# A change to a kernel

A Trainium2 kernel in raw Bass. Each change is traced through the code before it is run; then its result is given, and at the end why.

## The inputs

The reference program's inputs, by name, type and shape:

~~~text
L0_attn_hidden_states: float32 [4, 1024, 512]
L0_attn_Wq: float32 [512, 512]
L0_attn_Wk: float32 [512, 512]
L0_attn_Wv: float32 [512, 512]
L0_attn_Wo: float32 [512, 512]
L0_attn_bank_weights: float32 [16, 4]
L0_attn_memories: float32 [4, 16, 32, 32]
L0_attn_memory_norms: float32 [4, 16, 32]
L0_ffn_w_gate: float32 [512, 2048]
L0_ffn_w_up: float32 [512, 2048]
L0_ffn_w_down: float32 [2048, 512]
L0_c: float32 [4, 512]
L0_wmod: float32 [512, 3072]
~~~

## The kernel

This version passes the check below. Parts that the changes do not touch are left out, as marked.

~~~python
from contextlib import ExitStack
import concourse.bass as bass
from concourse import mybir
F32 = mybir.dt.float32
F32R = mybir.dt.float32r
BF16 = mybir.dt.bfloat16
ALU = mybir.AluOpType
ACT = mybir.ActivationFunctionType
AX_X = mybir.AxisListType.X
P = 128
D = 512
T = 512
S = T // P
SLOTS = 2
K = D // P
B = 4
NB = 4
DH = 32
HG = P // DH
J = 4
CH = 512
LN_EPS = 1e-5
NORM_EPS = 1e-6
X_RING = 3
SA, CA, GA, SB, CB, GB = range(6)
def adaln_kernel(nc, x, wqT, woT, bank_w, mem_hd, norm_hd, w_gate, w_up, w_down, cT, wmod, out):
    tokens = x.shape[0]
    NT = tokens // T
    TB = NT // B
# ... lines 30 to 33 left out
    x1_dram = nc.dram_tensor("x1_scratch", (tokens, D), F32, kind="Internal").ap()
    acc_dram = nc.dram_tensor("acc_scratch", (tokens, D), F32, kind="Internal").ap()
    h2_dram = nc.dram_tensor("h2T_scratch", (NT, P, K * T), F32, kind="Internal").ap()
    gate_dram = nc.dram_tensor("gates_scratch", (2, B, D), F32, kind="Internal").ap()
    def tiled(dram):
        return dram.rearrange("(t p s) d -> t p s d", p=P, s=S)
    x_t, x1_t, acc_t, out_t = tiled(x), tiled(x1_dram), tiled(acc_dram), tiled(out)
    with ExitStack() as ctx:
        def sem(name):
            return ctx.enter_context(nc.semaphore(name))
        bank = [ctx.enter_context(nc.psum_tensor(f"bank{i}", [P, 512], F32)) for i in range(8)]
        w_raw = ctx.enter_context(nc.sbuf_tensor("w_raw", [P, K * CH], F32))
        with ExitStack() as phase_a:
            def sba(name, shape, dt=F32):
                return phase_a.enter_context(nc.sbuf_tensor(name, shape, dt))
            wq_hi = sba("wq_hi", [P, K, D], F32R)
            wq_lo = sba("wq_lo", [P, K, D], F32R)
            h1_hi = sba("h1_hi", [P, K, T], F32R)
            h1_lo = sba("h1_lo", [P, K, T], F32R)
            xn1 = sba("xn1", [P, S, D])
            h1_full = sba("h1_full", [P, 2, T])
            exp_q = sba("exp_q", [P, 2, T])
            x_ring = sba("x_ring", [P, X_RING, S, D])
# ... lines 57 to 62 left out
            with ExitStack() as setup_only:
                wmod_sb = setup_only.enter_context(nc.sbuf_tensor("wmod_sb", [P, 2, K, D], F32))
            banks_r = [banks_r0, sba("banks_r1", [P, K, NB, P])]
# ... lines 66 to 68 left out
            attn_scaled = sba("attn_scaled", [P, D])
            wo_hi = sba("wo_hi", [P, K, D], F32R)
            wo_lo = sba("wo_lo", [P, K, D], F32R)
            ga_all = sba("ga_all", [P, B, D])
            mem_raw = sba("mem_raw", [P, K, NB, DH])
            xn2 = sba("xn2", [P, S, D])
            h2_full = sba("h2_full", [P, K, T])
            ident = sba("ident", [P, P])
            ones = sba("ones", [P, P])
            norm_raw = sba("norm_raw", [P, K, NB])
            norm_bd = sba("norm_bd", [P, K, NB, HG])
            bank_sb = sba("bank_sb", [P, K * HG, NB])
            bank_red = sba("bank_red", [P, K * HG])
            active_sum = sba("active_sum", [P, NB])
            bank_gate = sba("bank_gate", [P, K, NB, HG])
            inv_norm = sba("inv_norm", [P, 2, K * NB * HG])
            cT_sb = sba("cT_sb", [P, K, B])
# ... lines 86 to 91 stand in the diff
            ln_sd = sba("ln_sd", [P, 2, S])
            ln_rstd = sba("ln_rstd", [P, 2, S])
            ln_shift = sba("ln_shift", [P, 2, S])
        def sbb(name, shape, dt=F32):
            return ctx.enter_context(nc.sbuf_tensor(name, shape, dt))
        def in_halves(name, shape):
            return [sbb(f"{name}_hi", shape, F32R), sbb(f"{name}_lo", shape, F32R)]
        gate_w, up_w, down_w = [None] * SLOTS, [None] * SLOTS, [None] * SLOTS
        gate_w[0] = in_halves("gate_w0", [P, K, J, P])
        up_w[0] = in_halves("up_w0", [P, K, J, P])
        h2_raw = sbb("h2_raw", [P, K, T])
        h2_hi = sbb("h2_hi", [P, K, T], F32R)
        h2_lo = sbb("h2_lo", [P, K, T], F32R)
        over_x1 = sbb("over_x1", [P, 2, S, D])
# ... lines 106 to 108 left out
        pair_hi = sbb("pair_hi", [P, 2, T])
        pair_lo = sbb("pair_lo", [P, 2, T])
        first_wins = sbb("first_wins", [P, 2, T], BF16)
        both_of = sbb("both_of", [P, 2, T], BF16)
        one_each = sbb("one_each", [P, 1, T], BF16)
        keep = sbb("keep", [P, J, T], BF16)
        hs_hi = sbb("hs_hi", [P, J, T], F32R)
        hs_lo = sbb("hs_lo", [P, J, T], F32R)
        y = over_x1[:, 0]
        over_x1_rest = over_x1[:, 1]
        gb_row = over_x1_rest[:, 0]
        ffn_scaled = over_x1_rest[:, 1:3]
        gate_w[1] = in_halves("gate_w1", [P, K, J, P])
# ... lines 122 to 135 stand in the diff
        var_done, sd_done, rstd_done, shift_done = (
            [sem(f"{name}{i + 1}") for i in range(2)] for name in ("var_done", "sd_done", "rstd_done", "shift_done"))
        xn1_done, t1_done, h1_full_done, h1_hi_done, h1_lo_done = map(sem, (
            "xn1_done", "t1_done", "h1_full_done", "h1_hi_done", "h1_lo_done"))
        q_done, exp_done, neg_done, sigma_done, sigma_hi_done, sigma_lo_done = map(sem, (
            "q_done", "exp_done", "neg_done", "sigma_done", "sigma_hi_done", "sigma_lo_done"))
        norm_done, clip_done, recip_done, r_done = map(sem, ("norm_done", "clip_done", "recip_done", "r_done"))
        banks_done, banks_r_done, half_sum_done, comb_done = map(sem, (
            "banks_done", "banks_r_done", "half_sum_done", "comb_done"))
        combT_done, combT_hi_done, combT_lo_done = map(sem, ("combT_done", "combT_hi_done", "combT_lo_done"))
        wo_done, attn_scaled_done, x1_done = map(sem, ("wo_done", "attn_scaled_done", "x1_done"))
        xn2_done, t2_done, h2_full_done = map(sem, ("xn2_done", "t2_done", "h2_full_done"))
        w_in = [sem(f"w_in{i}") for i in range(3 * CHUNKS)]
        w_hi_done, w_lo_dve, w_lo_pool = map(sem, ("w_hi_done", "w_lo_dve", "w_lo_pool"))
        h2_in, h2_hi_done, h2_lo_done = map(sem, ("h2_in", "h2_hi_done", "h2_lo_done"))
        gate_done, up_done, silu_done, h_done, abs_done = map(sem, (
            "gate_done", "up_done", "silu_done", "h_done", "abs_done"))
        mask_step, kept_done, hs_hi_done, hs_lo_done, down_done = map(sem, (
            "mask_step", "kept_done", "hs_hi_done", "hs_lo_done", "down_done"))
        y_in, y_scaled, y_done, y_out = map(sem, ("y_in", "y_scaled", "y_done", "y_out"))
# ... lines 156 to 169 left out
        SPLITS = [(0, 0), (0, 1), (1, 0), (1, 1), (0, 2), (1, 2),
                  (2, 0), (2, 1), (3, 0), (3, 1), (2, 2), (3, 2)]
        RANK = {cm: i for i, cm in enumerate(SPLITS)}
        DVE_SPLITS = 4
        def w_lo_wait(eng, cm):
            if RANK[cm] < DVE_SPLITS:
                eng.wait_ge(w_lo_dve, RANK[cm] + 1)
            else:
                eng.wait_ge(w_lo_pool, RANK[cm] + 1 - DVE_SPLITS)
        def place(t):
            return (t + 1) % X_RING
        @block.sync
        def _(sp):
# ... lines 183 to 210 stand in the diff
            def store_h2(t):
                sp.wait_ge(h2_full_done, 4 * t + 4)
                sp.dma_start(h2_dram[t].rearrange("p (k n) -> p k n", k=K), h2_full[:]).then_inc(h2_out, 16)
            def load_w(cm):
                sp.dma_start(w_stage(*cm), w_dram(*cm)).then_inc(w_in[RANK[cm]], 16)
            for t in range(1, NT):
                if t == NT - 1:
                    sp.wait_ge(sigma_done, 4 * NT)
                    sp.wait_ge(x1_out, 16 * (t - 1))
                    sp.dma_start(h2_raw[:], h2_dram[0].rearrange("p (k n) -> p k n", k=K)).then_inc(h2_in, 16)
                store_x1(t - 1)
                if t + 2 < NT:
                    sp.wait_ge(xn2_done, 4 * t)
                    sp.wait_ge(x1_out, 16 * t)
                    sp.dma_start(x_ring[:, place(t + 2)], x_t[t + 2]).then_inc(x_in[place(t + 2)], 16)
# ... lines 226 to 279 left out
            load_y(acc_t, 0)
            with sp.Fori(NT + 1, NT2 - 1) as t:
                sp.wait_ge(h2_lo_done, 4 * t + 4)
                sp.dma_start(h2_raw[:], h2_dram[t - NT + 1].rearrange("p (k n) -> p k n", k=K)).then_inc(h2_in, 16)
                store_y(out_t, t - NT - 1, t - 1)
                load_y(acc_t, t - NT)
            t = NT2 - 1
            store_y(out_t, NT - 2, t - 1)
            load_y(acc_t, NT - 1)
            store_y(out_t, NT - 1, t)
        @block.gpsimd
        def _(pool):
            nc.gpsimd.memset(ident[:], 0.0).then_inc(ident_zero, 1)
# ... lines 293 to 300 stand in the diff
                    nc.gpsimd.tensor_tensor(sigma_lo[:, g], sigma[:, g], sigma_hi[:, g].bitcast(F32),
                                            ALU.subtract).then_inc(sigma_lo_done, 1)
            def h2_low(t2):
                for k in range(K):
                    pool.wait_ge(h2_hi_done, 4 * t2 + k + 1)
                    nc.gpsimd.tensor_tensor(h2_lo[:, k], h2_raw[:, k], h2_hi[:, k].bitcast(F32),
                                            ALU.subtract).then_inc(h2_lo_done, 1)
            def tile(t, first=False, last=False):
                for s in range(S):
                    u = 4 * t + s
                    r = banks_r[s % 2]
                    pool.wait_ge(banks_r_done, 4 * u + 4)
                    nc.gpsimd.tensor_tensor(r[:, :, 0:2], r[:, :, 0:2], r[:, :, 2:4],
                                            ALU.add).then_inc(half_sum_done, 1)
                    pool.wait_ge(half_sum_done, u + 1)
                    if not (first and s == 0):
                        pool.wait_ge(combT_done, u)
                    nc.gpsimd.tensor_tensor(combined[:], r[:, :, 0], r[:, :, 1],
                                            ALU.add).then_inc(comb_done, 1)
                    if last and s == 1:
                        h2_low(0)
# ... lines 322 to 327 stand in the diff
            tile(NT - 1, last=True)
            def split_w(cm):
                hi, lo, raw = w_split_views(*cm)
                pool.wait_ge(w_hi_done, RANK[cm] + 1)
                nc.gpsimd.tensor_tensor(lo[:], raw, hi[:].bitcast(F32), ALU.subtract).then_inc(w_lo_pool, 1)
            def hs_low(n):
                for j in range(J):
                    pool.wait_ge(hs_hi_done, 4 * n + j + 1)
                    nc.gpsimd.tensor_tensor(hs_lo[:, j], h_abs[:, j], hs_hi[:, j].bitcast(F32),
                                            ALU.subtract).then_inc(hs_lo_done, 1)
            def tile_b(t2, last=False):
                hs_low(2 * t2 - 1)
                hs_low(2 * t2)
# ... lines 341 to 367 left out
        def _(act):
            act.wait_ge(small_in, 16)
            nc.scalar.activation(silu_c[:], cT_sb[:], ACT.Silu).then_inc(silu_c_ready, 1)
            def normalize(t, which, dst, done):
                act.wait_ge(shift_done[which], t + 1)
                for s in range(S):
                    nc.scalar.activation(dst[:, s], x_ring[:, place(t), s], ACT.Identity,
                                         bias=ln_shift[:, which, s:s + 1],
                                         scale=ln_rstd[:, which, s:s + 1]).then_inc(done, 1)
            def ln_sqrt(t, which):
                act.wait_ge(var_done[which], t + 1)
                nc.scalar.activation(ln_sd[:, which], ln_var[:, which], ACT.Sqrt).then_inc(sd_done[which], 1)
            def h1_split(t, first=False):
                def full(k):
# ... lines 382 to 385 left out
                    nc.scalar.activation(h1_full[:, k % 2], bank[6 + k % 2][:], ACT.Identity,
                                         bias=mods[:, 0, k, bass.ds(b, 1)] if not first else mods[:, 0, k, 0:1],
                                         scale=mods[:, 1, k, bass.ds(b, 1)] if not first else mods[:, 1, k, 0:1]
                                         ).then_inc(h1_full_done, 1)
                def hi(k):
                    act.wait_ge(h1_full_done, 4 * t + k + 1)
                    nc.scalar.activation(h1_hi[:, k], h1_full[:, k % 2], ACT.Copy).then_inc(h1_hi_done, 1)
# ... lines 393 to 402 left out
            def h2_affine(t, first=False, blocks=range(K)):
                b = t // TB
                for k in blocks:
# ... lines 406 to 408 left out
                    nc.scalar.activation(h2_full[:, k], bank[6 + k % 2][:], ACT.Identity,
                                         bias=mods[:, 2, k, bass.ds(b, 1)],
                                         scale=mods[:, 3, k, bass.ds(b, 1)]).then_inc(h2_full_done, 1)
            def sigma_exp(t, g, first=False):
                act.wait_ge(q_done, 4 * t + g + 1)
                if not (first and g < 2):
                    act.wait_ge(sigma_done, 4 * t + g - 1)
                nc.scalar.activation(exp_q[:, g % 2], bank[g][:], ACT.Relu, scale=-1.0).then_inc(neg_done, 1)
                act.wait_ge(neg_done, 4 * t + g + 1)
                nc.scalar.activation(exp_q[:, g % 2], exp_q[:, g % 2], ACT.Exp, scale=-1.0).then_inc(exp_done, 1)
            def sigma_high(t, g):
                act.wait_ge(sigma_done, 4 * t + g + 1)
                nc.scalar.activation(sigma_hi[:, g], sigma[:, g], ACT.Copy).then_inc(sigma_hi_done, 1)
            def sigma_all(t, first=False, between=lambda: None):
                sigma_exp(t, 0, first)
                between()
                sigma_exp(t, 1, first)
                sigma_high(t, 0)
                sigma_exp(t, 2)
                sigma_high(t, 1)
                sigma_exp(t, 3)
                sigma_high(t, 2)
                sigma_high(t, 3)
            def combT_high(u, par, warm=True):
                act.wait_ge(combT_done, u + 1)
                if warm:
# ... lines 435 to 454 stand in the diff
                    def transposed():
                        if not (first and s == 0):
                            combT_high(u - 1, (s - 1) % 2, warm=not (first and s <= 2))
                    if s == 0:
                        transposed()
# ... lines 460 to 465 stand in the diff
                            ln_sqrt(t - 1, 1)
                    if s == 2:
                        if not last:
                            h1_split(t + 1)
                        transposed()
                        if not first:
                            normalize(t - 1, 1, xn2, xn2_done)
                    if s == 3:
                        if not first:
                            h2_affine(t - 1, blocks=(0, 1))
                        transposed()
                    if last and s == 0:
# ... lines 478 to 487 left out
                else:
                    sigma_all(t + 1, between=h2_rest)
            def split_w(cm):
                hi, _, raw = w_split_views(*cm)
                act.wait_ge(w_in[RANK[cm]], 16)
                nc.scalar.activation(hi[:], raw, ACT.Copy).then_inc(w_hi_done, 1)
            def h2_high(t2):
                act.wait_ge(h2_in, 16 * (t2 + 1))
                for k in range(K):
                    nc.scalar.activation(h2_hi[:, k], h2_raw[:, k], ACT.Copy).then_inc(h2_hi_done, 1)
            tile(0, first=True)
            act.wait_ge(wa_lo, 1)
            act.wait_ge(mods_ready, 2)
# ... lines 501 to 504 left out
            def hs_high(n, first=False):
                if not first:
                    act.wait_ge(down_done, 4 * n)
                for j in range(J):
                    act.wait_ge(kept_done, 4 * n + j + 1)
                    nc.scalar.activation(hs_hi[:, j], h_abs[:, j], ACT.Copy).then_inc(hs_hi_done, 1)
            def silu(n, j, first=False):
# ... lines 512 to 514 left out
                nc.scalar.activation(silu_g[:, j % 2], bank[2 * (j % 2)][:], ACT.Silu).then_inc(silu_done, 1)
            def absolute(n, cc, j, first=False):
# ... lines 517 to 519 left out
                nc.scalar.activation(h_abs[:, j], h_act[:, cc, j], ACT.Abs).then_inc(abs_done, 1)
# ... lines 521 to 539 left out
            ln_sqrt(last_tile, 1)
            silu(0, 1, first=True)
            normalize(last_tile, 1, xn2, xn2_done)
# ... lines 543 to 585 left out
        def _(dve):
            chain = [0]
            def link(ins):
                chain[0] += 1
                ins.then_inc(setup_dve, 1)
                dve.wait_ge(setup_dve, chain[0])
            def ln_stats(t, which, s, done):
                nc.vector.bn_stats(ln_raw[:, which, s], x_ring[:, place(t), s]).then_inc(done, 1)
# ... lines 594 to 597 left out
            def ln_variance(which):
                ins = nc.vector.tensor_scalar(ln_var[:, which], ln_mv[:, which, :, 1], LN_EPS, None, ALU.add)
                ins.then_inc(var_done[which], 1)
            def ln_scalars(t, which):
                dve.wait_ge(sd_done[which], t + 1)
                nc.vector.reciprocal(ln_rstd[:, which], ln_sd[:, which]).then_inc(rstd_done[which], 1)
                dve.wait_ge(rstd_done[which], t + 1)
                nc.vector.scalar_tensor_tensor(out=ln_shift[:, which], in0=ln_mv[:, which, :, 0], scalar=-1.0,
                                               in1=ln_rstd[:, which], op0=ALU.mult,
                                               op1=ALU.mult).then_inc(shift_done[which], 1)
            def h1_low(t, blocks=range(K)):
                for k in blocks:
                    dve.wait_ge(h1_hi_done, 4 * t + k + 1)
                    nc.vector.tensor_tensor(h1_lo[:, k], h1_full[:, k % 2], h1_hi[:, k].bitcast(F32),
                                            ALU.subtract).then_inc(h1_lo_done, 1)
            def sigma_of(t, g):
                dve.wait_ge(exp_done, 4 * t + g + 1)
                nc.vector.scalar_tensor_tensor(out=sigma[:, g], in0=bank[g][:], scalar=0.0, in1=exp_q[:, g % 2],
                                               op0=ALU.max, op1=ALU.add).then_inc(sigma_done, 1)
            nc.vector.memset(ones[:], 1.0).then_inc(consts_ready, 1)
            nc.vector.memset(xn2[:], 0.0)
            link(nc.vector.memset(norm_bd[:], 0.0))
            dve.wait_ge(x_in[place(0)], 16)
            for s in range(S):
                ln_stats(0, 0, s, bn1_done)
# ... lines 623 to 636 stand in the diff
                for k in range(K):
# ... lines 638 to 645 stand in the diff
            dve.wait_ge(bank_exp, 1)
            link(nc.vector.tensor_reduce(bank_red[:], bank_sb[:], AX_X, ALU.add))
            link(nc.vector.reciprocal(bank_red[:], bank_red[:]))
            link(nc.vector.tensor_tensor(bank_sb[:], bank_sb[:],
                                         bank_red[:].unsqueeze(2).broadcast_to([P, K * HG, NB]), ALU.mult))
            dve.wait_ge(active_mm, 1)
            link(nc.vector.tensor_reduce(active_sum[:],
                                         bank[5][:, 0:K * NB].rearrange("p (k n) -> p n k", k=K), AX_X, ALU.add))
            link(nc.vector.tensor_scalar(active_sum[:], active_sum[:], NORM_EPS, None, ALU.is_ge))
            for k in range(K):
                ins = nc.vector.tensor_tensor(bank_gate[:, k],
                                              bank_sb[:, HG * k:HG * k + HG].rearrange("p h n -> p n h"),
                                              active_sum[:].unsqueeze(2).broadcast_to([P, NB, HG]), ALU.mult)
            link(ins)
            dve.wait_ge(wa_hi, 2)
# ... lines 661 to 681 stand in the diff
                nc.vector.tensor_tensor(attn_scaled[:], bank[4][:], ga_all[:, b], ALU.mult
                                        ).then_inc(attn_scaled_done, 1)
                dve.wait_ge(attn_scaled_done, u + 1)
                xs = x_ring[:, place(tp), sp_]
                nc.vector.tensor_tensor(xs, xs, attn_scaled[:], ALU.add).then_inc(x1_done, 1)
                dve.wait_ge(x1_done, u + 1)
                ln_stats(tp, 1, sp_, bn2_done)
            def combT_low(u, par):
                dve.wait_ge(combT_hi_done, u + 1)
                nc.vector.tensor_tensor(combT_lo[par][:].rearrange("p k n -> p (k n)"), bank[5][:],
                                        combT_hi[par][:].rearrange("p k n -> p (k n)").bitcast(F32),
                                        ALU.subtract).then_inc(combT_lo_done, 1)
            def split_w_low(cm):
                hi, lo, raw = w_split_views(*cm)
                dve.wait_ge(w_hi_done, RANK[cm] + 1)
                nc.vector.tensor_tensor(lo[:], raw, hi[:].bitcast(F32), ALU.subtract).then_inc(w_lo_dve, 1)
            def scale_banks(u, s, first=False, between=lambda: None):
# ... lines 699 to 702 left out
                nc.vector.tensor_scalar(inv, bank[6][:, 0:K * NB * HG], NORM_EPS, None,
                                        ALU.max).then_inc(clip_done, 1)
                between()
                dve.wait_ge(clip_done, u + 1)
                nc.vector.reciprocal(inv, inv).then_inc(recip_done, 1)
                dve.wait_ge(recip_done, u + 1)
                nc.vector.tensor_tensor(inv, inv, bank_gate[:].rearrange("p k n h -> p (k n h)"),
                                        ALU.mult).then_inc(r_done, 1)
                dve.wait_ge(r_done, u + 1)
                for g in range(K):
                    dve.wait_ge(banks_done, 4 * u + g + 1)
                    r = inv[:, g * NB * HG:(g + 1) * NB * HG]
                    nc.vector.tensor_tensor(
                        banks_r[s % 2][:, g].rearrange("p n (h e) -> p (n h) e", h=HG),
                        bank[g][:].rearrange("p (a e) -> p a e", e=DH),
                        r.unsqueeze(2).broadcast_to([P, NB * HG, DH]), ALU.mult).then_inc(banks_r_done, 1)
            def tile(t, x_wait=None, first=False, last=False):
# ... lines 720 to 746 left out
                scale_banks(u, 0, first, between=lambda: None if last else ln_scalars(t + 1, 0))
# ... lines 748 to 753 left out
                    ln_aggregate(t - 1, 1, ag2_done)
                    ln_variance(1)
                if last:
                    split_w_low(SPLITS[0])
                scale_banks(u + 2, 0, first, between=lambda: None if first else ln_scalars(t - 1, 1))
                if not last:
                    h1_low(t + 1, (0, 1))
                if first:
                    dve.wait_ge(ga_in, 16 * B)
                attn_rest(t, 0, u)
                if not last:
                    h1_low(t + 1, (2, 3))
                combT_low(u + 1, 1)
# ... lines 767 to 772 stand in the diff
                    nxt = 2 + i
                    fills = r + (1 + nxt // X_RING)
                    tile(r * X_RING + (1 + i), lambda: dve.wait_ge(x_in[place(nxt)], fills * 16))
            tile(NT - 1, last=True)
            def hidden_act(n, cc, j):
                dve.wait_ge(silu_done, 4 * n + j + 1)
                dve.wait_ge(up_done, 4 * n + j + 1)
                nc.vector.tensor_tensor(h_act[:, cc, j], bank[2 * (j % 2) + 1][:], silu_g[:, j % 2],
                                        ALU.mult).then_inc(h_done, 1)
            MASK_STEPS = 10
            def sparsify(n, cc):
                def step(ins):
                    ins.then_inc(mask_step, 1)
# ... lines 786 to 791 left out
                step(nc.vector.tensor_tensor(first_wins[:], even, odd, ALU.is_ge))
                done(2)
                step(nc.vector.tensor_tensor(both_of[:, 0], pair_lo[:, 0], pair_hi[:, 1], ALU.is_ge))
# ... lines 795 to 798 left out
                step(nc.vector.tensor_tensor(first_wins[:], first_wins[:],
                                             one_each[:].broadcast_to([P, 2, T]), ALU.mult))
                done(7)
                step(nc.vector.tensor_tensor(keep[:, 0:J:2], both_of[:], first_wins[:], ALU.add))
# ... lines 803 to 805 left out
                for j in range(J):
                    nc.vector.tensor_tensor(h_abs[:, j], keep[:, j], h_act[:, cc, j],
                                            ALU.mult).then_inc(kept_done, 1)
            def add_ffn(t2):
                dve.wait_ge(y_in, 32 * (t2 + 1))
                for s in range(S):
                    dve.wait_ge(down_done, 4 * (2 * t2 + 1) + s + 1)
                    nc.vector.tensor_tensor(ffn_scaled[:, s % 2], bank[4 + s][:], gb_row,
                                            ALU.mult).then_inc(y_scaled, 1)
                    dve.wait_ge(y_scaled, 4 * t2 + s + 1)
                    nc.vector.tensor_tensor(y[:, s], y[:, s], ffn_scaled[:, s % 2], ALU.add).then_inc(y_done, 1)
# ... lines 817 to 833 left out
            ln_scalars(NT - 1, 1)
            hidden_act(0, 0, 1)
            split_w_low(SPLITS[2])
            hidden_act(0, 0, 2)
            split_w_low(SPLITS[3])
            hidden_act(0, 0, 3)
            tile_b(0, first=True)
            with dve.Fori(1, NT2) as t2:
                tile_b(t2)
            add_ffn(NT2 - 1)
        @block.tensor
        def _(pe):
            def mm3(out_, stat, mov, start, stop):
# ... lines 847 to 864 stand in the diff
                                              ident[:])
                ins.then_inc(done, 1)
            def t1(t, k):
                if k == 0:
                    pe.wait_ge(xn1_done, 4 * t + 4)
                if k >= 2:
                    pe.wait_ge(h1_full_done, 4 * t + k - 1)
                ln_transpose(xn1, t, k, t1_done)
            def t2(t, k):
                if k == 0:
                    pe.wait_ge(xn2_done, 4 * t + 4)
                if k >= 2:
                    pe.wait_ge(h2_full_done, 4 * t + k - 1)
                ln_transpose(xn2, t, k, t2_done)
            def q_block(t, g, first=False):
                if not first:
                    pe.wait_ge(banks_r_done, 4 * (4 * t - 1) + g + 1)
                for k in range(K):
                    if g == 0:
                        pe.wait_ge(h1_lo_done, 4 * t + k + 1)
                    ins = mm3(bank[g][:], (wq_hi[:, k, g * P:(g + 1) * P], wq_lo[:, k, g * P:(g + 1) * P]),
                              (h1_hi[:, k], h1_lo[:, k]), k == 0, k == K - 1)
                ins.then_inc(q_done, 1)
            def norms(u, s):
                for g in range(K):
                    cols = slice(g * NB * HG, (g + 1) * NB * HG)
                    ins = nc.tensor.matmul(bank[6][:, cols], sigma[:, g, s * P:(s + 1) * P],
                                           norm_bd[:, g].rearrange("p n h -> p (n h)"), start=True, stop=True)
                ins.then_inc(norm_done, 1)
            def banks_of(t, s):
                u = 4 * t + s
                for g in range(K):
# ... lines 897 to 900 left out
                    mm3(bank[g][:], (sigma_hi[:, g, s * P:(s + 1) * P], sigma_lo[:, g, s * P:(s + 1) * P]),
                        (mem_hi[:, g], mem_lo[:, g]), True, True).then_inc(banks_done, 1)
            def comb_transpose(u, first=False):
# ... lines 904 to 906 left out
                for g in range(K):
                    ins = nc.tensor.transpose(bank[5][:, g * P:(g + 1) * P], combined[:, g], ident[:])
                ins.then_inc(combT_done, 1)
            def wo_product(u, par, first=False):
# ... lines 911 to 913 left out
                for g in range(K):
                    ins = mm3(bank[4][:], (combT_hi[par][:, g], combT_lo[par][:, g]),
                              (wo_hi[:, g], wo_lo[:, g]), g == 0, g == K - 1)
                ins.then_inc(wo_done, 1)
            pe.wait_ge(ident_ready, 1)
            for k in range(K):
                if k == 1:
                    pe.wait_ge(mods_ready, 1)
                t1(0, k)
            pe.wait_ge(consts_ready, 1)
            pe.wait_ge(norm_in, 48)
            nc.tensor.matmul(bank[5][:, 0:K * NB], ones[:], norm_raw[:].rearrange("p k n -> p (k n)"),
                             start=True, stop=True).then_inc(active_mm, 1)
# ... lines 927 to 946 stand in the diff
                    wo_product(u - 2, 0)
                    comb_transpose(u - 1)
# ... lines 949 to 959 stand in the diff
                banks_of(t, 2)
# ... lines 961 to 967 stand in the diff
                    t1(t + 1, 3)
                comb_transpose(u + 1)
                if last:
                    pe.wait_ge(clip_done, u + 3)
                else:
                    pe.wait_ge(h1_full_done, 4 * (t + 1) + 3)
# ... lines 974 to 980 stand in the diff
                        pe.wait_ge(h1_full_done, 4 * (t + 1) + 4)
                    t2(t - 1, 1)
                comb_transpose(u + 2)
                if last:
                    pe.wait_ge(banks_r_done, 16 * NT)
# ... lines 986 to 992 stand in the diff
                    for g in range(1, K):
                        q_block(t + 1, g)
            def gate_or_up(t2, cc, chunk, j, m, first=False):
                n = 2 * t2 + cc
                hi, lo = (gate_w, up_w)[m][cc]
                if j == 0:
                    w_lo_wait(pe, (chunk, m))
                if not (first and j < 2):
                    pe.wait_ge((silu_done, h_done)[m], 4 * n + j - 1)
                for k in range(K):
                    if cc == 0 and j == 0 and m == 0:
                        pe.wait_ge(h2_lo_done, 4 * t2 + k + 1)
                    ins = mm3(bank[2 * (j % 2) + m][:], (hi[:, k, j], lo[:, k, j]),
                              (h2_hi[:, k], h2_lo[:, k]), k == 0, k == K - 1)
                ins.then_inc((gate_done, up_done)[m], 1)
# ... lines 1008 to 1015 left out
            def down(t2, cc, chunk, first=False):
# ... lines 1017 to 1023 left out
                for s in range(S):
                    for j in range(J):
# ... lines 1026 to 1028 left out
                        ins = mm3(bank[4 + s][:], (hs_hi[:, j, cols], hs_lo[:, j, cols]),
                                  (down_w[cc][0][:, j], down_w[cc][1][:, j]),
                                  cc == 0 and j == 0, cc == SLOTS - 1 and j == J - 1)
                    ins.then_inc(down_done, 1)
# ... lines 1033 to 1059 left out
_INS = ["x", "wqT", "woT", "bank_w", "mem_hd", "norm_hd", "w_gate", "w_up", "w_down", "cT", "wmod"]
def kernel(**inputs):
# ... lines 1062 to 1070 left out
    laid = {
        "x": x.reshape(b * s, d),
        "wqT": a["L0_attn_Wq"].T,
# ... lines 1074 to 1093 left out
~~~

## The check

Each version is built for the chip and then run in the instruction-level simulator with its race detector on. The run must end, and the outputs must be finite and agree with the reference within bounds. A version can fail by a data race, a semaphore race, a deadlock, NaN or inf, wrong values, a read of memory that it has not written, or a refusal by the build. The simulator fills memory that was never written with NaN and refuses most reads of bytes that still belong to an earlier tile.

## Change 1, to the kernel above

~~~diff
--- before.py
+++ after.py
@@ -86,6 +86,8 @@
             silu_c = sba("silu_c", [P, K, B])
             mods = sba("mods", [P, 4, K, B])
             gates = sba("gates", [B, 2, D])
+            gate_sign = sba("gate_sign", [B, 2, D])
+            mod_rows = sba("mod_rows", [B, 2, D])
             ln_raw = sba("ln_raw", [P, 2, S, 6])
             ln_mv = sba("ln_mv", [P, 2, S, 2])
             ln_var = sba("ln_var", [P, 2, S])
@@ -122,14 +124,15 @@
         up_w[1] = in_halves("up_w1", [P, K, J, P])
         down_w[0] = in_halves("down_w0", [P, J, D])
         down_w[1] = in_halves("down_w1", [P, J, D])
-        small_in, norm_in, wmod1_in, wmod2_in, wmod_gates_in, wq_in, wo_in = map(sem, (
-            "small_in", "norm_in", "wmod1_in", "wmod2_in", "wmod_gates_in", "wq_in", "wo_in"))
+        small_in, norm_in, wq_in, wo_in = map(sem, ("small_in", "norm_in", "wq_in", "wo_in"))
+        wmod_in = [sem(f"wmod_in{i}") for i in range(6)]
         x_in = [sem(f"x_in{i}") for i in range(X_RING)]
         gates_out, ga_in, x1_out, h2_out = map(sem, ("gates_out", "ga_in", "x1_out", "h2_out"))
         ident_zero, ident_ready, consts_ready, setup_dve = map(sem, (
             "ident_zero", "ident_ready", "consts_ready", "setup_dve"))
-        silu_c_ready, mods_mm, gates_mm, active_mm, mods_ready, gates_ready = map(sem, (
-            "silu_c_ready", "mods_mm", "gates_mm", "active_mm", "mods_ready", "gates_ready"))
+        silu_c_ready, mods_mm, rows_mm, rows_done, gates_mm, active_mm, mods_ready, gates_ready = map(sem, (
+            "silu_c_ready", "mods_mm", "rows_mm", "rows_done", "gates_mm", "active_mm", "mods_ready", "gates_ready"))
+        gate_sign_done, gate_abs_done = map(sem, ("gate_sign_done", "gate_abs_done"))
         bank_shifted, bank_exp, mem_bd_ready, wa_hi, wa_lo, gate_ready = map(sem, (
             "bank_shifted", "bank_exp", "mem_bd_ready", "wa_hi", "wa_lo", "gate_ready"))
         bn1_done, ag1_done, bn2_done, ag2_done = map(sem, ("bn1_done", "ag1_done", "bn2_done", "ag2_done"))
@@ -183,28 +186,32 @@
             with nc.allow_non_contiguous_dma(reason="16-byte rows of small tables"):
                 sp.dma_start(cT_sb[:], cT.rearrange("(k p) b -> p k b", p=P)).then_inc(small_in, 16)
                 wmod_k = wmod.rearrange("(k p) (i n) -> p i k n", p=P, n=D)
-                for i, block_ in enumerate((SA, CA)):
-                    sp.dma_start(wmod_sb[:, i], wmod_k[:, block_]).then_inc(wmod1_in, 16)
+                def load_mod(block_, place_):
+                    sp.dma_start(place_, wmod_k[:, block_]).then_inc(wmod_in[block_], 16)
+                load_mod(SA, wmod_sb[:, 0])
                 sp.dma_start(x_ring[:, place(0)], x_t[0]).then_inc(x_in[place(0)], 16)
-                sp.dma_start(banks_r[0][:].rearrange("p a b c -> p a (b c)"),
-                             wqT.rearrange("(k p) n -> p k n", p=P)).then_inc(wq_in, 16)
+                load_mod(CA, wmod_sb[:, 1])
                 sp.dma_start(norm_raw[:], norm_hd.rearrange("(k p) n -> p k n", p=P)).then_inc(norm_in, 16)
                 sp.dma_start(mem_raw[:], mem_hd.rearrange("(k p) n e -> p k n e", p=P)).then_inc(norm_in, 16)
                 sp.dma_start(bank_sb[:], bank_w.partition_broadcast(P)).then_inc(norm_in, 16)
-                for i, block_ in enumerate((GA, GB)):
-                    sp.dma_start(x_ring[:, place(2 - i)], wmod_k[:, block_]).then_inc(wmod_gates_in, 16)
+                sp.dma_start(banks_r[0][:].rearrange("p a b c -> p a (b c)"),
+                             wqT.rearrange("(k p) n -> p k n", p=P)).then_inc(wq_in, 16)
+                load_mod(GA, x_ring[:, place(2)])
                 sp.dma_start(h2_full[:], woT.rearrange("(k p) n -> p k n", p=P)).then_inc(wo_in, 16)
+                sp.dma_start(x_ring[:, place(1)], x_t[1]).then_inc(x_in[place(1)], 16)
                 sp.wait_ge(mods_mm, 1)
-                for i, block_ in enumerate((SB, CB)):
-                    sp.dma_start(wmod_sb[:, i], wmod_k[:, block_]).then_inc(wmod2_in, 16)
+                load_mod(GB, wmod_sb[:, 0])
+                sp.wait_ge(gate_ready, 1)
+                load_mod(SB, xn2[:])
                 sp.wait_ge(gates_mm, 2)
-                for t in (1, 2):
-                    sp.dma_start(x_ring[:, place(t)], x_t[t]).then_inc(x_in[place(t)], 16)
+                sp.dma_start(x_ring[:, place(2)], x_t[2]).then_inc(x_in[place(2)], 16)
             sp.wait_ge(gates_ready, 1)
             sp.dma_start(gate_dram.rearrange("g b d -> b g d"), gates[:]).then_inc(gates_out, 16)
             sp.wait_ge(gates_out, 16)
             for b in range(B):
                 sp.dma_start(ga_all[:, b], gate_dram[0, b].partition_broadcast(P)).then_inc(ga_in, 16)
+            sp.wait_ge(wa_lo, 1)
+            load_mod(CB, h2_full[:])
             def store_x1(t):
                 sp.wait_ge(x1_done, 4 * t + 4)
                 sp.dma_start(x1_t[t], x_ring[:, place(t)]).then_inc(x1_out, 16)
@@ -293,8 +300,6 @@
             pool.wait_ge(ident_zero, 1)
             nc.gpsimd.affine_select(out=ident[:], in_=ident[:], compare_op=ALU.not_equal, fill=1.0, base=0,
                                     pattern=[[-1, P]], channel_multiplier=1).then_inc(ident_ready, 1)
-            pool.wait_ge(wa_hi, 3)
-            nc.gpsimd.tensor_tensor(wo_lo[:], h2_full[:], wo_hi[:].bitcast(F32), ALU.subtract).then_inc(wa_lo, 1)
             def sigma_low(t):
                 for g in range(K):
                     pool.wait_ge(sigma_hi_done, 4 * t + g + 1)
@@ -322,6 +327,8 @@
                 if not last:
                     sigma_low(t + 1)
             sigma_low(0)
+            pool.wait_ge(wa_hi, 3)
+            nc.gpsimd.tensor_tensor(wo_lo[:], h2_full[:], wo_hi[:].bitcast(F32), ALU.subtract).then_inc(wa_lo, 1)
             tile(0, first=True)
             with pool.Fori(1, NT - 1) as t:
                 tile(t)
@@ -435,20 +442,26 @@
                     act.wait_ge(wo_done, u - 1)
                 nc.scalar.activation(combT_hi[par][:].rearrange("p k n -> p (k n)"), bank[5][:],
                                      ACT.Copy).then_inc(combT_hi_done, 1)
+            ln_sqrt(0, 0)
+            normalize(0, 0, xn1, xn1_done)
             act.wait_ge(wq_in, 16)
             nc.scalar.activation(wq_hi[:], banks_r[0][:].rearrange("p a b c -> p a (b c)"),
                                  ACT.Copy).then_inc(wa_hi, 1)
-            act.wait_ge(bank_shifted, 1)
-            nc.scalar.activation(bank_sb[:], bank_sb[:], ACT.Exp).then_inc(bank_exp, 1)
-            ln_sqrt(0, 0)
-            normalize(0, 0, xn1, xn1_done)
             act.wait_ge(mods_ready, 1)
             h1_split(0, first=True)
             act.wait_ge(mem_bd_ready, 1)
             nc.scalar.activation(mem_hi[:], xn2[:], ACT.Copy).then_inc(wa_hi, 1)
+            act.wait_ge(bank_shifted, 1)
+            nc.scalar.activation(bank_sb[:], bank_sb[:], ACT.Exp).then_inc(bank_exp, 1)
+            sigma_all(0, first=True)
             act.wait_ge(wo_in, 16)
             nc.scalar.activation(wo_hi[:], h2_full[:], ACT.Copy).then_inc(wa_hi, 1)
-            sigma_all(0, first=True)
+            for i in range(2):
+                act.wait_ge(gate_sign_done, i + 1)
+                nc.scalar.activation(gates[:, i], bank[4 + i][0:B, :], ACT.Abs, scale=2.0).then_inc(gate_abs_done, 1)
+            def copy_row(i):
+                act.wait_ge(rows_mm, i + 1)
+                nc.scalar.activation(mod_rows[:, i], bank[7][0:B, :], ACT.Copy).then_inc(rows_done, 1)
             def tile(t, first=False, last=False):
                 for s in range(S):
                     u = 4 * t + s
@@ -460,6 +473,8 @@
                         if not last:
                             ln_sqrt(t + 1, 0)
                             normalize(t + 1, 0, xn1, xn1_done)
+                    if first and s in (1, 3):
+                        copy_row(s // 2)
                     if s == 1:
                         transposed()
                         if not first:
@@ -623,14 +638,11 @@
             dve.wait_ge(bn1_done, 4)
             ln_aggregate(0, 0, ag1_done)
             ln_variance(0)
-            dve.wait_ge(wa_hi, 1)
-            nc.vector.tensor_tensor(wq_lo[:], banks_r[0][:].rearrange("p a b c -> p a (b c)"),
-                                    wq_hi[:].bitcast(F32), ALU.subtract)
+            ln_scalars(0, 0)
             dve.wait_ge(norm_in, 48)
             link(nc.vector.tensor_reduce(bank_red[:], bank_sb[:], AX_X, ALU.max))
             nc.vector.tensor_tensor(bank_sb[:], bank_sb[:], bank_red[:].unsqueeze(2).broadcast_to([P, K * HG, NB]),
                                     ALU.subtract).then_inc(bank_shifted, 1)
-            ln_scalars(0, 0)
             mem_bd = xn2[:].rearrange("p k (n h e) -> p k n h e", n=NB, h=HG)
             for hh in range(HG):
                 rows = slice(DH * hh, DH * hh + DH)
@@ -638,8 +650,11 @@
                     nc.vector.tensor_copy(mem_bd[rows, k, :, hh, :], mem_raw[rows, k])
                 ins = nc.vector.tensor_copy(norm_bd[rows, :, :, hh], norm_raw[rows])
             ins.then_inc(mem_bd_ready, 1)
+            dve.wait_ge(wa_hi, 1)
+            nc.vector.tensor_tensor(wq_lo[:], banks_r[0][:].rearrange("p a b c -> p a (b c)"),
+                                    wq_hi[:].bitcast(F32), ALU.subtract)
             dve.wait_ge(mods_mm, 1)
-            mm = bank[7][:, 0:4 * K * B].rearrange("p (i k b) -> p i k b", i=4, k=K)
+            mm, mm2 = (bank[i][:, 0:2 * K * B].rearrange("p (i k b) -> p i k b", i=2, k=K) for i in (7, 6))
             nc.vector.tensor_copy(mods[:, 0], mm[:, 0])
             nc.vector.tensor_scalar(mods[:, 1], mm[:, 1], 1.0, None, ALU.add).then_inc(mods_ready, 1)
             h1_low(0)
@@ -661,21 +676,14 @@
             nc.vector.tensor_tensor(mem_lo[:], xn2[:], mem_hi[:].bitcast(F32), ALU.subtract).then_inc(gate_ready, 1)
             for g in range(K):
                 sigma_of(0, g)
-            dve.wait_ge(mods_mm, 2)
-            nc.vector.tensor_copy(mods[:, 2], mm[:, 2])
-            nc.vector.tensor_scalar(mods[:, 3], mm[:, 3], 1.0, None, ALU.add).then_inc(mods_ready, 1)
-            dve.wait_ge(gates_mm, 2)
-            gate_abs = banks_r[0][0:B, 0:2].rearrange("b i n c -> b i (n c)")
             for i in range(2):
-                nc.vector.tensor_copy(gates[:, i], bank[3 + i][0:B, :]).then_inc(setup_dve, 1)
-            chain[0] += 2
-            dve.wait_ge(setup_dve, chain[0])
-            link(nc.vector.scalar_tensor_tensor(out=gate_abs, in0=gates[:], scalar=-1.0, in1=gates[:],
-                                                op0=ALU.mult, op1=ALU.max))
-            link(nc.vector.tensor_scalar(gate_abs, gate_abs, 0.25, None, ALU.max))
-            link(nc.vector.tensor_scalar(gates[:], gates[:], 0.0, 2.0, ALU.is_ge, ALU.mult))
-            nc.vector.scalar_tensor_tensor(out=gates[:], in0=gates[:], scalar=-1.0, in1=gate_abs,
-                                           op0=ALU.add, op1=ALU.mult).then_inc(gates_ready, 1)
+                dve.wait_ge(gates_mm, i + 1)
+                nc.vector.tensor_scalar(gate_sign[:, i], bank[4 + i][0:B, :], 0.0, 0.5, ALU.is_ge,
+                                        ALU.subtract).then_inc(gate_sign_done, 1)
+            dve.wait_ge(gate_sign_done, 2)
+            dve.wait_ge(gate_abs_done, 2)
+            nc.vector.scalar_tensor_tensor(out=gates[:], in0=gates[:], scalar=0.5, in1=gate_sign[:],
+                                           op0=ALU.max, op1=ALU.mult).then_inc(gates_ready, 1)
             def attn_rest(tp, sp_, u):
                 dve.wait_ge(wo_done, u + 1)
                 b = tp // TB
@@ -767,6 +775,10 @@
                 scale_banks(u + 3, 1, first)
                 attn_rest(t, 1, u + 1)
                 combT_low(u + 2, 0)
+                if first:
+                    dve.wait_ge(mods_mm, 2)
+                    nc.vector.tensor_copy(mods[:, 2], mm2[:, 0])
+                    nc.vector.tensor_scalar(mods[:, 3], mm2[:, 1], 1.0, None, ALU.add).then_inc(mods_ready, 1)
             tile(0, lambda: dve.wait_ge(x_in[place(1)], 16), first=True)
             with dve.Fori(0, (NT - 2) // X_RING) as r:
                 for i in range(X_RING):
@@ -847,18 +859,22 @@
                 nc.tensor.matmul(out_, stat[0], mov[0], start=start, stop=False)
                 nc.tensor.matmul(out_, stat[0], mov[1], start=False, stop=False)
                 return nc.tensor.matmul(out_, stat[1], mov[0], start=False, stop=stop)
-            def mod_scalars(i, at_block):
+            def mod_scalars(i, block_):
+                pe.wait_ge(wmod_in[block_], 16)
                 for f in range(K):
                     for k in range(K):
                         at = (i * K + f) * B
-                        ins = nc.tensor.matmul(bank[7][:, at:at + B],
-                                               wmod_sb[:, at_block, k, f * P:(f + 1) * P], silu_c[:, k],
-                                               start=(k == 0), stop=(k == K - 1))
+                        ins = nc.tensor.matmul(bank[7][:, at:at + B], wmod_sb[:, i, k, f * P:(f + 1) * P],
+                                               silu_c[:, k], start=(k == 0), stop=(k == K - 1))
+                return ins
+            def mod_row(block_, staged, to):
+                pe.wait_ge(wmod_in[block_], 16)
+                for k in range(K):
+                    ins = nc.tensor.matmul(to[0:B, :], silu_c[:, k], staged[:, k], start=(k == 0), stop=(k == K - 1))
                 return ins
             pe.wait_ge(silu_c_ready, 1)
-            pe.wait_ge(wmod1_in, 32)
-            mod_scalars(0, 0)
-            mod_scalars(1, 1).then_inc(mods_mm, 1)
+            mod_scalars(0, SA)
+            mod_scalars(1, CA).then_inc(mods_mm, 1)
             def ln_transpose(src, t, k, done):
                 for s in range(S):
                     ins = nc.tensor.transpose(bank[6 + k % 2][:, s * P:(s + 1) * P], src[:, s, k * P:(k + 1) * P],
@@ -927,20 +943,9 @@
             pe.wait_ge(wa_hi, 1)
             for g in range(K):
                 q_block(0, g, first=True)
-            pe.wait_ge(sigma_done, 4)
-            pe.wait_ge(wmod2_in, 32)
-            mod_scalars(2, 0)
-            mod_scalars(3, 1).then_inc(mods_mm, 1)
-            pe.wait_ge(wmod_gates_in, 32)
-            for i, staged in enumerate((place(2), place(1))):
-                for k in range(K):
-                    ins = nc.tensor.matmul(bank[3 + i][0:B, :], silu_c[:, k], x_ring[:, staged, k],
-                                           start=(k == 0), stop=(k == K - 1))
-                ins.then_inc(gates_mm, 1)
-            pe.wait_ge(gates_ready, 1)
-            pe.wait_ge(mods_ready, 2)
+            mod_row(GA, x_ring[:, place(2)], bank[4]).then_inc(gates_mm, 1)
             pe.wait_ge(gate_ready, 1)
-            pe.wait_ge(wa_lo, 1)
+            mod_row(GB, wmod_sb[:, 0], bank[5]).then_inc(gates_mm, 1)
             def tile(t, first=False, last=False):
                 u = 4 * t
                 if not first:
@@ -949,11 +954,15 @@
                 pe.wait_ge(sigma_done, 4 * t + 4)
                 norms(u, 0)
                 banks_of(t, 0)
+                if first:
+                    mod_row(SB, xn2, bank[7]).then_inc(rows_mm, 1)
                 if not first:
                     wo_product(u - 1, 1)
                 pe.wait_ge(clip_done, u + 1)
                 norms(u + 1, 1)
                 banks_of(t, 1)
+                if first:
+                    pe.wait_ge(gates_ready, 1)
                 comb_transpose(u, first=first)
                 pe.wait_ge(clip_done, u + 2)
                 norms(u + 2, 2)
@@ -961,7 +970,11 @@
                 if not last:
                     pe.wait_ge(clip_done, u + 3)
                     t1(t + 1, 0)
+                    if first:
+                        pe.wait_ge(rows_done, 1)
                     t1(t + 1, 1)
+                if first:
+                    pe.wait_ge(wa_lo, 1)
                 wo_product(u, 0, first=first)
                 if not last:
                     t1(t + 1, 2)
@@ -974,7 +987,10 @@
                 norms(u + 3, 3)
                 banks_of(t, 3)
                 wo_product(u + 1, 1)
-                if not first:
+                if first:
+                    pe.wait_ge(h1_full_done, 8)
+                    mod_row(CB, h2_full, bank[7]).then_inc(rows_mm, 1)
+                else:
                     pe.wait_ge(clip_done, u + 4)
                     t2(t - 1, 0)
                     if not last:
@@ -986,7 +1002,16 @@
                     gate_or_up(0, 0, 0, 0, 0, first=True)
                 else:
                     q_block(t + 1, 0)
-                if not first:
+                if first:
+                    pe.wait_ge(rows_done, 2)
+                    pe.wait_ge(clip_done, 4)
+                    for i in range(2):
+                        for f in range(K):
+                            at = (i * K + f) * B
+                            ins = nc.tensor.transpose(bank[6][:, at:at + B], mod_rows[:, i, f * P:(f + 1) * P],
+                                                      ident[0:B, 0:B])
+                    ins.then_inc(mods_mm, 1)
+                else:
                     t2(t - 1, 2)
                     t2(t - 1, 3)
                 if not last:
~~~

### Trace

1. The hunks, in diff order.
- Allocations: `gate_sign` and `mod_rows`, each `[B, 2, D]` F32, enter phase A before `ln_raw`.
- Semaphores: six `wmod_in`, plus `rows_mm`, `rows_done`, `gate_sign_done`, `gate_abs_done`. Three old wmod semaphores go.
- SP: GA to `x_ring[:, place(2)]`, GB to `wmod_sb[:, 0]`, SB to `xn2`, CB to `h2_full`; x tile 1 is loaded early.
- Pool: `wo_lo` moves behind `sigma_low(0)`.
- ACT: setup is reordered, gate Abs reads banks 4 and 5, and `copy_row` reads bank 7.
- DVE: `wq_lo` moves, gate arithmetic is new, and `mods[:, 2:4]` come from bank 6 at the end of tile 0.
- PE: `mod_row` writes banks 4, 5 and 7. The waits for `gates_ready` and `wa_lo` move into tile 0, and eight transposes go to bank 6.

2. Space. Each new tensor takes 2*512*4 = 4096 bytes on every partition. Before `ln_raw`, the named large tensors plus one reading of the omitted lines (six 8 KiB tensors, then 10 KiB) give 186368 bytes. Ident and ones add 1024, the small tables 1808, `gates` 4096, the new pair 8192, the ln tables 384 and `w_raw` 8192. The sum is 210064. The Trainium skill gives 224 - 16, about 208 KiB, as usable. It fits by about 2,700 bytes on this reading; the omitted lines prevent certainty.

3. Does the 8 KiB shift put the live ln tables under an early phase B write? Phase B counted the same way ends at about 201728, with `down_w[1]` at 185344..201728 (hi, then lo from 193536). The ln tables lay at 193296..193680, across hi and lo; they now lie at 201488..201872, across the end of lo. The overlaid tensor was already one of theirs. `gate_sign` and `mod_rows` are dead after tile 0. No new pairing appears on this layout.

4. `wmod_sb` is freed before `banks_r1` is allocated, so `banks_r[1]` lies on `wmod_sb[:, 0]`. Can DVE write it while GB is in use? GB loads after `sp.wait_ge(mods_mm, 1)`, when SA and CA have been read. PE reads it in `mod_row(GB, ...)`, which raises `gates_mm` to 2. DVE waits `gates_mm` 2 before its tile 0, and only there does `scale_banks(u + 1, 1)` write `banks_r[1]`.

5. `x_ring`: place(0)=1, place(1)=2, place(2)=0. GA is in slot 0 and x tile 2 goes there after `sp.wait_ge(gates_mm, 2)`. Slot 2 has no staging now, so x tile 1 may land early. Each `x_in` still gets 16 for its first fill.

6. `xn2`: DVE builds the block diagonal, ACT makes `mem_hi` (`wa_hi` = 2), DVE makes `mem_lo` after `wa_hi` 2 and increments `gate_ready`. SP waits `gate_ready` before SB. PE waits `wmod_in[SB]`, reads, and increments `rows_mm`. The next writer is `normalize(0, 1, xn2, ...)` on ACT in tile 1; ACT waited `rows_mm` 1 in `copy_row(0)`. Closed.

7. `h2_full`: `wo_hi` raises `wa_hi` to 3, Pool waits for 3 and makes `wo_lo`, and SP waits `wa_lo` before CB. The next writer, `h2_affine(0)` in tile 1, follows ACT's wait on `rows_mm` 2.

8. Banks 4 and 5. Bank 5 last held `active_mm`, read by DVE before `gate_ready`, and PE waits `gate_ready` before GB. Could DVE and ACT collide as two readers, which the Trainium skill's PSUM page calls an error? DVE reads bank 4+i and increments `gate_sign_done`; ACT waits `gate_sign_done` i+1 first, so the readings of one bank are ordered. The next PE writes are `comb_transpose(0)` and `wo_product(0, 0)`, both behind `pe.wait_ge(gates_ready, 1)`, and `gates_ready` follows `gate_abs_done` 2.

9. Gate values. Sign is 1 - 0.5 or 0 - 0.5, thus ±0.5. ACT gives 2|g|. max(2|g|, 0.5) times ±0.5 equals ±max(|g|, 0.25). The old form was (2*[g>=0] - 1)*max(|g|, 0.25). They are equal. DVE waits for both operands.

10. Bank 7. SB row: the earlier `t1(0, 3)` data was consumed by `h1_full`, then hi, then `h1_lo_done` 4, which `q_block(0, 0)` waited for. `t1(1, 1)` then waits `rows_done` 1. CB row: the last writer is `t1(1, 3)`, consumed at `h1_full_done` 8, and PE waits for 8. Tile 1's writers follow PE's wait on `rows_done` 2.

11. Bank 6. Norms of s=3 are released by `clip_done` 4, waited before the transposes. Is DVE's read of `mm2` ordered before `norms(4, 0)` overwrites bank 6? PE waits `sigma_done` 8 there. `sigma_of(1, g)` needs `q_block(1, g)`, which needs `banks_r_done` 13 or more, raised by `scale_banks(3)`. After that DVE's tile 0 prints only `attn_rest`, `combT_low` and the mods lines, so `sigma_of(1, ...)` comes in tile 1, behind the mods reads on a FIFO engine. Closed.

12. Transpose shape: input `[4, 128]`, identity `[4, 4]`, output `[128, 4]` at column (i*K + f)*B. `mm2` unpacks `(i k b)` with i=0 as SB and i=1 as CB. `mods[:, 3]` adds 1.0. All F32, all starting at partition 0.

13. Setup deadlock check. ACT: `ln_sqrt(0, 0)` needs `var_done`, and DVE's `ln_scalars(0, 0)` follows it directly. ACT `wq_hi` gives `wa_hi` 1, and DVE passes `bank_shifted` and `mem_bd_ready` before waiting for it. DVE then makes mods and serves `h1_low(0)` beside `h1_split(0)`. ACT then does `mem_hi` and Exp, and DVE reaches `bank_exp`. `wa_hi` order is wq, mem, wo, matching waits 1, 2, 3. `wq_lo` still precedes `h1_low`, whose count gates PE.

14. Pool: `sigma_low(0)` needs `sigma_hi_done` 4 from `sigma_all(0)`, then `wa_hi` 3 from the next ACT conversion. PE waits `wa_lo` only before `wo_product(0, 0)`. SP reaches GB, SB, gates and ga without a wait on tile 0 output except `gates_ready`, which precedes DVE's tile.

15. Tile 0. PE: SB row after `banks_of(0, 0)`; ACT's `copy_row(0)` follows `normalize(1, 0, ...)`, which depends on DVE scaling of s=0 only. ACT s=2 does `h1_split(1)` and `combT_high(1)`, enabling `wo_product(1, 1)` and `h1_full_done` 8, hence the CB row. ACT s=3 copies it, then `comb_transpose(2)` feeds `combT_high(2)`. PE does `q_block(1, 0)` with `banks_r_done` 13, then the transposes and `mods_mm` 2, so DVE continues. PE needs no DVE tile 1 work before that.

16. `mods[:, 2:4]` is read first by `h2_affine(0)`, after ACT's `wait_ge(mods_ready, 2)` following tile 0. `h1_split(1)` reads only rows 0 and 1. The `setup_dve` chain loses its increments and its count together.

17. No fault was found. The riskiest access is DVE's late read of bank 6 against `norms(4, 0)`, closed by `pe.wait_ge(sigma_done, 4 * t + 4)`. What remains open is space and overlay in omitted lines. The forecast is a pass.

Verdict before the run: it passes the check (chance of passing: 87 in 100).

### Result

The version passed the check.

## Why change 1 passed

A near version failed with a data race:

~~~text
PsumBankConflict: PSUM bank conflict (core 0): Activation READ(bank4) and the earlier DVE READ(bank4) both use PSUM bank 4, partitions 0-31, and nothing orders them: the earlier instruction is DVE instruction #58 and engine Activation is only synchronized with DVE instructions through #57.
Prior Instruction I-1795 : DVE TensorScalarPtr wait:S[gates_mm]>=1 out=[dt.float32@gate_sign_set:[[1024, 4], [1, 512]]] in=[dt.float32@bank4_set:[[512, 4], [1, 512]], 0, 0.5] op0=AluOpType.is_ge reverse0=False op1=AluOpType.subtract reverse1=False apply_transpose=False is_tensor_scalar_addr=False is_scalar_tensor_tensor=False is_tensor_tensor_scan=False negate_second_output=False  update:S[setup_dve]++1
[cut]
~~~

From that version to this one:

~~~diff
--- before.py
+++ after.py
@@ -133,5 +133,5 @@
         silu_c_ready, mods_mm, rows_mm, rows_done, gates_mm, active_mm, mods_ready, gates_ready = map(sem, (
             "silu_c_ready", "mods_mm", "rows_mm", "rows_done", "gates_mm", "active_mm", "mods_ready", "gates_ready"))
-        gate_abs_done = sem("gate_abs_done")
+        gate_sign_done, gate_abs_done = map(sem, ("gate_sign_done", "gate_abs_done"))
         bank_shifted, bank_exp, mem_bd_ready, wa_hi, wa_lo, gate_ready = map(sem, (
             "bank_shifted", "bank_exp", "mem_bd_ready", "wa_hi", "wa_lo", "gate_ready"))
@@ -458,5 +458,5 @@
             nc.scalar.activation(wo_hi[:], h2_full[:], ACT.Copy).then_inc(wa_hi, 1)
             for i in range(2):
-                act.wait_ge(gates_mm, i + 1)
+                act.wait_ge(gate_sign_done, i + 1)
                 nc.scalar.activation(gates[:, i], bank[4 + i][0:B, :], ACT.Abs, scale=2.0).then_inc(gate_abs_done, 1)
             def copy_row(i):
@@ -680,7 +680,6 @@
                 dve.wait_ge(gates_mm, i + 1)
                 nc.vector.tensor_scalar(gate_sign[:, i], bank[4 + i][0:B, :], 0.0, 0.5, ALU.is_ge,
-                                        ALU.subtract).then_inc(setup_dve, 1)
-            chain[0] += 2
-            dve.wait_ge(setup_dve, chain[0])
+                                        ALU.subtract).then_inc(gate_sign_done, 1)
+            dve.wait_ge(gate_sign_done, 2)
             dve.wait_ge(gate_abs_done, 2)
             nc.vector.scalar_tensor_tensor(out=gates[:], in0=gates[:], scalar=0.5, in1=gate_sign[:],
~~~

The change lets Activation and DVE both read the gate sums in `bank[4]` and `bank[5]`. DVE takes the sign with `tensor_scalar`, and Activation takes `ACT.Abs` with `scale=2.0`. This is where it could most easily have broken. `act.wait_ge(gate_sign_done, i + 1)` makes Activation's read of `bank[4 + i]` start only after DVE's read of that bank has completed. PE writes those banks again only behind `pe.wait_ge(gates_ready, 1)`, which follows both readers.

In the near version Activation waited for `gates_mm`, PE's increment, which releases both readers at once. The message names this pair: Activation READ(bank4) against DVE READ(bank4) on partitions 0-31, with Activation synchronized with DVE only through #57 while the earlier read is #58. DVE's increment went to `setup_dve`, for which Activation did not wait.

The deciding rule, stated in the message and in the Trainium skill's PSUM page, is that two engines need an order on one bank × quadrant even when both only read. The page reports wrong data and `PSUM_COLLISION` on trn2 for ScalarE and VectorE reads that overlap. The chip behaviour of this kernel is not run.

The trace in hindsight. The forecast was right. Step 8 decided it: it asked about two readers of one bank and closed the question with the wait on `gate_sign_done`, the line that the near version lacks. Recounted: 210064 bytes against about 212,800 leaves about 2,700; `banks_r_done` 13 guards `q_block(1, 0)`; `sigma_done` 8 guards `norms(4, 0)`; `h1_full_done` 8 guards the CB row. Steps 2 and 3 rested on left-out allocations. The pass settles that the build found space and that the checker found no unordered overlay, but not the byte addresses. The trace named no fault. Step 17 ranked the bank 6 read as the riskiest, while the near run failed at bank 4.

To carry over. When a change gives a second engine a read of a PSUM bank, check that one reader waits for the other's completion. A shared wait on the PE producer orders neither read against the other.
